# A change to a kernel

A Trainium2 kernel in Tile for eight cores. Each change is traced through the code before it is run; then its result is given, and at the end why.

## The reference

~~~python
import numpy as np
import jax
import jax.numpy as jnp
def _softmax(x, axis=-1):
    return jax.nn.softmax(x, axis=axis)
def _gelu(x):
    return jax.nn.gelu(x, approximate=True)
def _silu(x):
    return jax.nn.silu(x)
def _sigmoid(x):
    return jax.nn.sigmoid(x)
def _layernorm(x, axis=-1, eps=1e-05):
    m = jnp.mean(x, axis=axis, keepdims=True)
    v = jnp.var(x, axis=axis, keepdims=True)
    return (x - m) / jnp.sqrt(v + eps)
def _scatter_add(tgt, idx, src, axis=0):
    return tgt.at[idx].add(src)
def _segment_sum(src, seg, n):
    return jax.ops.segment_sum(src, seg, n)
kernel_name = 'mk_prb_d1_jaxref_r8_3d9be5'
def setup_float32(seed: int=0):
    np.random.seed(seed)
    _w = jnp.asarray
    def _L0_attn_setup():
        import jax, jax.numpy as jnp
        import numpy as np
        HEADS = 16
        key = jax.random.key(0)
        k1, k2, k3, k4 = jax.random.split(key, 4)
        C, T, E = (8, 512, 128)
        D = E // HEADS
        x = jax.random.normal(k1, (C, T, E), dtype=jnp.float32)
        Wq = jax.random.normal(k2, (D, D), dtype=jnp.float32) * (1.0 / np.sqrt(D))
        Wk = jax.random.normal(k3, (D, D), dtype=jnp.float32) * (1.0 / np.sqrt(D))
        Wv = jax.random.normal(k4, (D, D), dtype=jnp.float32) * (1.0 / np.sqrt(D))
        return {'x': x, 'Wq': Wq, 'Wk': Wk, 'Wv': Wv}
    _L0_attn_in = _L0_attn_setup()
    def _L0_ffn_setup():
        import jax, jax.numpy as jnp
        import numpy as np
        DIM = 128
        INTER = 176
        N_EXPERTS = 16
        TOPK = 2
        N_SHARED = 2
        SHARED_INTER = N_SHARED * INTER
        ROUTE_SCALE = 1.0
        key = jax.random.key(0)
        ks = jax.random.split(key, 16)
        s = 0.02
        return {'x': jax.random.normal(ks[0], (2, 256, DIM), dtype=jnp.float32), 'gate_w': jax.random.normal(ks[1], (DIM, N_EXPERTS), dtype=jnp.float32) * s, 'gate_b': jnp.zeros((N_EXPERTS,), dtype=jnp.float32), 'w1': jax.random.normal(ks[2], (N_EXPERTS, DIM, INTER), dtype=jnp.float32) * s, 'b1': jnp.zeros((N_EXPERTS, INTER), dtype=jnp.float32), 'w3': jax.random.normal(ks[3], (N_EXPERTS, DIM, INTER), dtype=jnp.float32) * s, 'b3': jnp.zeros((N_EXPERTS, INTER), dtype=jnp.float32), 'w2': jax.random.normal(ks[4], (N_EXPERTS, INTER, DIM), dtype=jnp.float32) * s, 'b2': jnp.zeros((N_EXPERTS, DIM), dtype=jnp.float32), 'sw1': jax.random.normal(ks[5], (DIM, SHARED_INTER), dtype=jnp.float32) * s, 'sb1': jax.random.normal(ks[6], (SHARED_INTER,), dtype=jnp.float32) * s, 'sw3': jax.random.normal(ks[7], (DIM, SHARED_INTER), dtype=jnp.float32) * s, 'sb3': jax.random.normal(ks[8], (SHARED_INTER,), dtype=jnp.float32) * s, 'sw2': jax.random.normal(ks[9], (SHARED_INTER, DIM), dtype=jnp.float32) * s, 'sb2': jax.random.normal(ks[10], (DIM,), dtype=jnp.float32) * s}
    _L0_ffn_in = _L0_ffn_setup()
    _d = {'L0_attn_x': _L0_attn_in['x'], 'L0_attn_Wq': _L0_attn_in['Wq'], 'L0_attn_Wk': _L0_attn_in['Wk'], 'L0_attn_Wv': _L0_attn_in['Wv'], 'L0_ffn_gate_w': _L0_ffn_in['gate_w'], 'L0_ffn_gate_b': _L0_ffn_in['gate_b'], 'L0_ffn_w1': _L0_ffn_in['w1'], 'L0_ffn_b1': _L0_ffn_in['b1'], 'L0_ffn_w3': _L0_ffn_in['w3'], 'L0_ffn_b3': _L0_ffn_in['b3'], 'L0_ffn_w2': _L0_ffn_in['w2'], 'L0_ffn_b2': _L0_ffn_in['b2'], 'L0_ffn_sw1': _L0_ffn_in['sw1'], 'L0_ffn_sb1': _L0_ffn_in['sb1'], 'L0_ffn_sw3': _L0_ffn_in['sw3'], 'L0_ffn_sb3': _L0_ffn_in['sb3'], 'L0_ffn_sw2': _L0_ffn_in['sw2'], 'L0_ffn_sb2': _L0_ffn_in['sb2']}
    _x0 = _d['L0_attn_x']
    _d['L0_attn_x'] = jax.random.normal(jax.random.fold_in(jax.random.key(0), 1), (16, 256, 128), dtype=_x0.dtype)
    del _x0
    return _d
def reference_float32(L0_attn_x, L0_attn_Wq, L0_attn_Wk, L0_attn_Wv, L0_ffn_gate_w, L0_ffn_gate_b, L0_ffn_w1, L0_ffn_b1, L0_ffn_w3, L0_ffn_b3, L0_ffn_w2, L0_ffn_b2, L0_ffn_sw1, L0_ffn_sb1, L0_ffn_sw3, L0_ffn_sb3, L0_ffn_sw2, L0_ffn_sb2):
    def _L0_attn_ref(x, Wq, Wk, Wv):
        import jax, jax.numpy as jnp
        import numpy as np
        HEADS = 16
        C, T, E = x.shape
        H = HEADS
        D = E // H
        xr = x.reshape(C, T, H, D)
        q = jnp.einsum('cthd,ed->cthe', xr, Wq)
        k = jnp.einsum('cthd,ed->cthe', xr, Wk)
        v = jnp.einsum('cthd,ed->cthe', xr, Wv)
        diag_scores = jnp.einsum('cthd,cthd->cth', q, k) / jnp.sqrt(jnp.asarray(E, x.dtype))
        probs = jax.nn.softmax(diag_scores, axis=0)
        vsum = v.sum(axis=1)
        attn = probs[..., None] * vsum[:, None, :, :]
        return attn.reshape(C, T, E)
    def _L0_ffn_ref(x, gate_w, gate_b, w1, b1, w3, b3, w2, b2, sw1, sb1, sw3, sb3, sw2, sb2):
        import jax, jax.numpy as jnp
        import numpy as np
        DIM = 128
        INTER = 176
        N_EXPERTS = 16
        TOPK = 2
        N_SHARED = 2
        SHARED_INTER = N_SHARED * INTER
        ROUTE_SCALE = 1.0
        shape = x.shape
        xf = x.reshape(-1, DIM)
        logits = xf @ gate_w + gate_b
        scores = jax.nn.softmax(logits.astype(jnp.float32), axis=-1)
        top_vals, top_idx = jax.lax.top_k(scores, TOPK)
        weights = (top_vals * ROUTE_SCALE).astype(x.dtype)
        cw = (jax.nn.one_hot(top_idx, N_EXPERTS, dtype=x.dtype) * weights[..., None]).sum(axis=1)
        h = jnp.einsum('td,edh->teh', xf, w1) + b1
        g = jnp.einsum('td,edh->teh', xf, w3) + b3
        a = jax.nn.silu(h) * g
        y = jnp.einsum('teh,ehd,te->td', a, w2, cw) + cw @ b2
        z = jax.nn.silu(xf @ sw1 + sb1) * (xf @ sw3 + sb3) @ sw2 + sb2
        return (y + z).reshape(shape)
    x = L0_attn_x
    xn = _layernorm(x, axis=-1)
    x = x + _L0_attn_ref(xn, L0_attn_Wq, L0_attn_Wk, L0_attn_Wv) + _L0_ffn_ref(xn, L0_ffn_gate_w, L0_ffn_gate_b, L0_ffn_w1, L0_ffn_b1, L0_ffn_w3, L0_ffn_b3, L0_ffn_w2, L0_ffn_b2, L0_ffn_sw1, L0_ffn_sb1, L0_ffn_sw3, L0_ffn_sb3, L0_ffn_sw2, L0_ffn_sb2)
    return x
_drawn_inputs = setup_float32
def setup_float32(seed=0):
    import zlib
    import numpy as np
    out = dict(_drawn_inputs(seed))
    spreads = {'L0_ffn_gate_b': (0.0, 0.8),
     'L0_ffn_b1': (0.0, 0.8),
     'L0_ffn_b3': (0.0, 0.8),
     'L0_ffn_b2': (0.0, 0.8)}
    factors = {'L0_ffn_gate_w': 7.468,
     'L0_ffn_w1': 8.0,
     'L0_ffn_w3': 8.0,
     'L0_ffn_w2': 8.0,
     'L0_ffn_sw1': 8.0,
     'L0_ffn_sb1': 8.0,
     'L0_ffn_sw3': 8.0,
     'L0_ffn_sb3': 8.0,
     'L0_ffn_sw2': 8.0,
     'L0_ffn_sb2': 18.143}
    for name, (base, spread) in spreads.items():
        noise = np.random.default_rng([zlib.crc32(name.encode()), seed]).standard_normal(out[name].shape)
        drawn = base * np.exp(spread * noise) if base else spread * noise
        out[name] = jnp.asarray(drawn.astype(out[name].dtype))
    for name, factor in factors.items():
        out[name] = (out[name] * factor).astype(out[name].dtype)
    return out
def setup_inputs():
    return {k: jnp.asarray(v).astype(jnp.bfloat16) for k, v in setup_float32(0).items()}
def reference(**inputs):
    out = reference_float32(**{k: v.astype(jnp.float32) for k, v in inputs.items()})
    return jax.tree.map(lambda v: v.astype(jnp.bfloat16), out)
~~~

## The kernel

This version passes the check below.

~~~python
from contextlib import ExitStack
import numpy as np
import ml_dtypes
import concourse.bass as bass
import concourse.tile as tile
from concourse import mybir
from concourse.replica_groups import (
    PhysicalAddress,
    get_dma_mask_from_physical,
    logical_to_physical_core_id,
)
BF = mybir.dt.bfloat16
F32 = mybir.dt.float32
ALU = mybir.AluOpType
ACTF = mybir.ActivationFunctionType
AX = mybir.AxisListType
GROUPS = [list(range(8))]
NG, NJ = 2, 11
SHW = [112, 112, 128]
N_SH = 3
N_T = N_SH + NG * NJ
VIA_ACT = {4, 7, 9, 12, 14, 17, 19, 22}
ON_DVE = {1, 3, 5, 8, 10, 13, 15, 18, 20, 21}
def input_shard_spec():
    return {"L0_attn_x": (None, ("core_a", "core_b", "hbm"), None)}
def _consts():
    p = np.arange(128)
    c16 = (p[:, None] // 8 == np.arange(16)[None, :]).astype(np.float64)
    a = np.concatenate([np.eye(128), c16], axis=1)
    hs = np.zeros((128, 4, 4, 16))
    he = np.zeros((128, 4, 128))
    for q in range(4):
        hs[:, q, q, :] = c16
        he[16 * q:16 * q + 16, q, :] = c16.T
    r16 = np.zeros((128, 128))
    r16[:16] = c16.T
    i8 = np.zeros((128, 128))
    i8[:8] = np.tile(np.eye(8), (1, 16))
    e8 = np.zeros((128, 2, 128))
    for g in range(2):
        e8[np.arange(128) // 16 + 8 * g, g, np.arange(128)] = 1.0
    c = np.concatenate([r16, i8, e8.reshape(128, 256)], axis=1)[:16]
    b = np.concatenate([hs.reshape(128, 256), he.reshape(128, 512)], axis=1)
    return [m.astype(ml_dtypes.bfloat16) for m in (a, b, c)]
def kernel(tc, ins, outs):
    nc = tc.nc
    V, S, G, T = nc.vector, nc.scalar, nc.gpsimd, nc.tensor
    out = outs[0][:, :, :]
    ins = {k.removeprefix("L0_"): v[(slice(None),) * len(v.shape)] for k, v in ins.items()}
    ca_np, cb_np, cs_np = _consts()
    ca_d = nc.inline_tensor(ca_np, name="ca_const")
    cb_d = nc.inline_tensor(cb_np, name="cb_const")
    cs_d = nc.inline_tensor(cs_np, name="cs_const")
    x = ins["attn_x"]
    with (
        tc.sbuf_pool(name="w", bufs=1) as wp,
        tc.sbuf_pool(name="s", bufs=4) as sp,
        tc.sbuf_pool(name="a0", bufs=8) as a0p,
        tc.sbuf_pool(name="a", bufs=8) as ap_,
        tc.psum_pool(name="pm", bufs=2) as pm,
        tc.psum_pool(name="ph", bufs=2) as ph,
        tc.psum_pool(name="pg", bufs=3) as pg,
        tc.psum_pool(name="py", bufs=1) as py,
        ExitStack() as stack,
    ):
        sched = ExitStack()
        sched.enter_context(tc.manual_schedule())
        def sb(shape, dt, name):
            return wp.tile(shape, dt, name=name)
        x_sb = sb([128, 4, 128], BF, "x_sb")
        ca = sb([128, 144], BF, "ca")
        gw = sb([128, 16], BF, "gw")
        gb = sb([128, 16], BF, "gb")
        sw1 = sb([128, 352], BF, "sw1")
        sw3 = sb([128, 352], BF, "sw3")
        sbr = sb([128, 6], BF, "sbr")
        w1 = [sb([128, 8, 176], BF, f"w1_{g}") for g in range(NG)]
        w3 = [sb([128, 8, 176], BF, f"w3_{g}") for g in range(NG)]
        w2 = [sb([128, NJ, 128], BF, f"w2_{g}") for g in range(NG)]
        cb = sb([128, 768], BF, "cb")
        cs16 = sb([16, 512], BF, "cs16")
        wqkv = sb([8, 3, 128], BF, "wqkv")
        br = sb([128, 2, NG, NJ], BF, "br")
        sw2 = sb([128, 3, 128], BF, "sw2")
        b2 = sb([16, 128], BF, "b2")
        cwT = sb([16, 512], BF, "cwT")
        ident = ca[:, 0:128]
        c16 = ca[:, 128:144]
        hs = cb[:, 0:256].rearrange("p (q m) -> p q m", q=4)
        he = cb[0:64, 256:768]
        r16 = cs16[:, 0:128]
        i8 = cs16[0:8, 128:256]
        e8 = cs16[:, 256:512].rearrange("e (g p) -> e g p", g=2)
        SY = nc.sync
        def windows(v, row):
            return bass.AP(v.tensor, v.offset, [[row, 128], [112 * row, 3], [1, row]])
        def load_w13(g):
            SY.dma_start(out=w1[g][:], in_=ins["ffn_w1"][8 * g:8 * g + 8].rearrange("e d h -> d e h"))
            SY.dma_start(out=w3[g][:], in_=ins["ffn_w3"][8 * g:8 * g + 8].rearrange("e d h -> d e h"))
        def load_w2(g):
            SY.dma_start(out=w2[g][:].rearrange("p j d -> p (j d)"),
                         in_=ins["ffn_w2"][8 * g:8 * g + 8].rearrange("e h d -> (e h d)").rearrange("(p f) -> p f", p=128))
        SY.dma_start(out=x_sb[:].rearrange("p q d -> p (q d)"), in_=x.rearrange("c (t q) d -> (c t) (q d)", q=4))
        S.dma_start(out=ca[:], in_=ca_d[:, :])
        S.dma_start(out=gw[:], in_=ins["ffn_gate_w"])
        S.dma_start(out=gb[:], in_=ins["ffn_gate_b"][None, :].to_broadcast([128, 16]))
        SY.dma_start(out=sw1[:], in_=ins["ffn_sw1"])
        SY.dma_start(out=sw3[:], in_=ins["ffn_sw3"])
        load_w13(0)
        SY.dma_start(out=cs16[:], in_=cs_d[:, :])
        SY.dma_start(out=sw2[:], in_=windows(ins["ffn_sw2"], 128))
        SY.dma_start(out=sw2[112:113, 0, :], in_=ins["ffn_sb2"][None, :])
        load_w2(0)
        SY.dma_start(out=cb[:], in_=cb_d[:, :])
        load_w13(1)
        load_w2(1)
        for k, nm in enumerate(("ffn_sb1", "ffn_sb3")):
            G.dma_start(out=sbr[:, 3 * k:3 * k + 3], in_=windows(ins[nm], 1).rearrange("p j o -> p (j o)"), allow_slow_non_contiguous=True)
        for k, nm in enumerate(("ffn_b1", "ffn_b3")):
            G.dma_start(out=br[:, k, :, :], in_=ins[nm].flatten().rearrange("(g p j) -> p g j", g=NG, j=NJ))
        for k, nm in enumerate(("attn_Wq", "attn_Wk", "attn_Wv")):
            G.dma_start(out=wqkv[:, k, :].rearrange("e (h d) -> e h d", h=16), in_=ins[nm][:, None, :].to_broadcast([8, 16, 8]))
        G.dma_start(out=b2[:], in_=ins["ffn_b2"])
        rstd = sb([128, 4], F32, "rstd")
        mv = sb([128, 4, 2], F32, "mv")
        eps = sb([128, 1], F32, "eps")
        ones = sb([128, 512], BF, "ones")
        V.memset(ones[:], 1.0)
        V.memset(eps[:], 1e-5)
        warm = sb([128, 1], F32, "warm")
        S.activation(out=warm[:], in_=eps[:], func=ACTF.Sqrt)
        dummy = pm.tile([128, 512], F32, name="dummy", tag="pm")
        def keep_warm(n, width=512):
            for _ in range(n):
                T.matmul(out=dummy[:, 0:width], lhsT=ones[:, 0:128], rhs=ones[:, 0:width], start=True, stop=True)
        st = sb([128, 4, 6], F32, "st")
        xn = sb([128, 4, 128], BF, "xn")
        xT = sb([128, 512], BF, "xT")
        cs = sb([128, 16], F32, "cs")
        lg = sb([128, 4, 16], F32, "lg")
        xnT = sb([128, 512], BF, "xnT")
        bc = lambda a: a.to_broadcast([128, 4, 16])
        keep_warm(5)
        for q in range(4):
            V.bn_stats(out=st[:, q, :], in_=x_sb[:, q, :])
        for q in range(4):
            V.bn_aggr(out=mv[:, q, :], in_=st[:, q, :])
        pxT = ph.tile([128, 512], BF, name="pxT", tag="h")
        for q in range(4):
            T.transpose(out=pxT[:, 128 * q:128 * q + 128], in_=x_sb[:, q, :], identity=ident)
        plg = pg.tile([128, 5, 16], F32, name="plg", tag="g")
        T.matmul(out=plg[:, 4, :], lhsT=ones[:, 0:128], rhs=gw[:], start=True, stop=True)
        keep_warm(2)
        S.activation(out=rstd[:], in_=mv[:, :, 1], func=ACTF.Sqrt, bias=eps[:], scale=1.0)
        S.copy(out=xT[:], in_=pxT[:])
        S.activation(out=warm[:], in_=eps[:], func=ACTF.Silu)
        V.tensor_copy(out=cs[:], in_=plg[:, 4, :])
        V.tensor_tensor(out=lg[:], in0=bc(cs[:, None, :]), in1=bc(mv[:, :, 0:1]), op=ALU.mult)
        V.reciprocal(out=rstd[:], in_=rstd[:])
        G.tensor_scalar(out=xn[:, 3, :], in0=x_sb[:, 3, :], scalar1=mv[:, 3, 0:1], scalar2=rstd[:, 3:4], op0=ALU.subtract, op1=ALU.mult)
        for q in range(3):
            V.tensor_scalar(out=xn[:, q, :], in0=x_sb[:, q, :], scalar1=mv[:, q, 0:1], scalar2=rstd[:, q:q + 1], op0=ALU.subtract, op1=ALU.mult)
        for q in range(4):
            T.matmul(out=plg[:, q, :], lhsT=xT[:, 128 * q:128 * q + 128], rhs=gw[:], start=True, stop=True)
        keep_warm(1)
        pxn = ph.tile([128, 512], BF, name="pxn", tag="h")
        for q in range(4):
            T.transpose(out=pxn[:, 128 * q:128 * q + 128], in_=xn[:, q, :], identity=ident)
        V.tensor_copy(out=xnT[:, 0:256], in_=pxn[:, 0:256])
        V.tensor_copy(out=xnT[:, 256:512], in_=pxn[:, 256:512])
        V.tensor_tensor(out=lg[:], in0=plg[:, 0:4, :], in1=lg[:], op=ALU.subtract)
        V.tensor_tensor(out=lg[:], in0=lg[:], in1=bc(rstd[:, :, None]), op=ALU.mult)
        V.tensor_tensor(out=lg[:], in0=lg[:], in1=bc(gb[:, None, :]), op=ALU.add)
        yacc = py.tile([128, 4, 128], F32, name="yacc")
        yflat = yacc[:].rearrange("p q d -> p (q d)")
        T.matmul(out=yflat, lhsT=ident, rhs=x_sb[:].rearrange("p q d -> p (q d)"), start=True, stop=False, skip_group_check=True)
        sbr32 = sb([128, 6], F32, "sbr32")
        br32 = sb([128, 2, NG, NJ], F32, "br32")
        G.tensor_copy(out=sbr32[:], in_=sbr[:])
        G.tensor_copy(out=br32[:], in_=br[:])
        gath = sb([128, 8, 512], BF, "gath")
        G.memset(gath[:].rearrange("p r f -> p (r f)").bitcast(F32), 0.0)
        tiles = {}
        w1f = [w[:].rearrange("d e h -> d (e h)").rearrange("d (p j) -> d p j", j=NJ) for w in w1]
        w3f = [w[:].rearrange("d e h -> d (e h)").rearrange("d (p j) -> d p j", j=NJ) for w in w3]
        cwB = [sb([128, 512], BF, f"cwB{g}") for g in range(NG)]
        def wts(i):
            if i < N_SH:
                m = SHW[i]
                return sw1[:, 112 * i:112 * i + m], sw3[:, 112 * i:112 * i + m], sbr32[0:m, i:i + 1], sbr32[0:m, 3 + i:4 + i], m
            g, j = divmod(i - N_SH, NJ)
            return w1f[g][:, :, j], w3f[g][:, :, j], br32[:, 0, g, j:j + 1], br32[:, 1, g, j:j + 1], 128
        def pe_hg(i):
            l1, l3, _, _, m = wts(i)
            h = ph.tile([128, 512], F32, name="h", tag="h")
            g = pg.tile([128, 512], F32, name="g", tag="g")
            T.matmul(out=h[0:m, :], lhsT=l1, rhs=xnT[:], start=True, stop=True)
            T.matmul(out=g[0:m, :], lhsT=l3, rhs=xnT[:], start=True, stop=True)
            tiles[i] = dict(h=h, g=g, m=m)
        def act_part(i):
            t = tiles[i]
            _, _, b1, b3, m = wts(i)
            t["s"] = s = sp.tile([128, 512], BF, name="s", tag="s")
            S.activation(out=s[0:m, :], in_=t["h"][0:m, :], func=ACTF.Silu, bias=b1, scale=1.0)
            if i in VIA_ACT:
                t["gs"] = gs = sp.tile([128, 512], BF, name="gs", tag="gs")
                S.activation(out=gs[:], in_=t["g"][:], func=ACTF.Identity, bias=b3, scale=1.0)
        def dve_part(i):
            t = tiles[i]
            _, _, b1, b3, m = wts(i)
            t["a0"] = a0 = a0p.tile([128, 512], BF, name="a0", tag="a0")
            if i == 0:
                V.memset(a0[96:128, :], 1.0)
            if i in VIA_ACT:
                V.tensor_tensor(out=a0[:], in0=t["gs"][:], in1=t["s"][:], op=ALU.mult)
            else:
                V.scalar_tensor_tensor(out=a0[0:m, :], in0=t["g"][0:m, :], scalar=b3, in1=t["s"][0:m, :], op0=ALU.add, op1=ALU.mult)
            if i < N_SH:
                t["a"] = a0
        def weigh(i):
            t = tiles[i]
            g, j = divmod(i - N_SH, NJ)
            t["a"] = a = ap_.tile([128, 512], BF, name="a", tag="a")
            eng = V if (i - N_SH) in ON_DVE else G
            eng.tensor_tensor(out=a[:], in0=t["a0"][:], in1=cwB[g][:], op=ALU.mult)
        def pe_y(i, last=False):
            a = tiles[i]["a"]
            if i < N_SH:
                k = (113, 112, 128)[i]
                rhs = sw2[0:k, i, :]
            else:
                g, j = divmod(i - N_SH, NJ)
                k, rhs = 128, w2[g][:, j, :]
            for q in range(4):
                T.matmul(out=yacc[:, q, :], lhsT=a[0:k, 128 * q:128 * q + 128], rhs=rhs, start=False, stop=last, skip_group_check=True)
        pe_hg(0)
        act_part(0)
        m8 = sb([128, 4, 8], F32, "m8")
        for q in range(4):
            V.max(out=m8[:, q, :], in_=lg[:, q, :])
        zz = sb([128, 4, 16], F32, "zz")
        msk = sb([128, 4, 16], F32, "msk")
        th = sb([128, 4, 16], F32, "th")
        dn = sb([128, 4, 16], F32, "dn")
        zs = sb([128, 4], F32, "zs")
        cw = sb([128, 4, 16], BF, "cw")
        V.tensor_tensor(out=zz[:], in0=lg[:], in1=bc(m8[:, :, 0:1]), op=ALU.subtract)
        S.activation(out=th[:], in_=zz[:], func=ACTF.Tanh, scale=0.5)
        V.tensor_tensor(out=msk[:], in0=lg[:], in1=bc(m8[:, :, 1:2]), op=ALU.is_ge)
        pe_hg(1)
        act_part(1)
        V.tensor_scalar(out=dn[:], in0=th[:], scalar1=-1.0, scalar2=1.0, op0=ALU.mult, op1=ALU.add)
        V.reciprocal(out=dn[:], in_=dn[:])
        V.scalar_tensor_tensor(out=zz[:], in0=th[:], scalar=1.0, in1=dn[:], op0=ALU.add, op1=ALU.mult)
        V.tensor_reduce(out=zs[:], in_=zz[:], axis=AX.X, op=ALU.add)
        V.tensor_tensor(out=msk[:], in0=msk[:], in1=zz[:], op=ALU.mult)
        V.reciprocal(out=zs[:], in_=zs[:])
        V.tensor_tensor(out=cw[:], in0=msk[:], in1=bc(zs[:, :, None]), op=ALU.mult)
        dve_part(0)
        pe_hg(2)
        act_part(2)
        pcw = pm.tile([16, 512], BF, name="pcw", tag="pm")
        for q in range(4):
            T.transpose(out=pcw[:, 128 * q:128 * q + 128], in_=cw[:, q, :], identity=ident)
        S.copy(out=cwT[:], in_=pcw[:])
        for g in range(NG):
            pcb = pm.tile([128, 512], F32, name="pcb", tag="pm")
            T.matmul(out=pcb[:], lhsT=e8[:, g, :], rhs=cwT[:], start=True, stop=True)
            S.copy(out=cwB[g][:], in_=pcb[:])
            if g == 0:
                pe_hg(3)
                act_part(3)
        dve_part(1)
        dve_part(2)
        bdv = sb([128, 128], BF, "bdv")
        bdm = sb([128, 128], BF, "bdm")
        mask3 = c16[:, :, None].to_broadcast([128, 16, 8])
        h16 = lambda a: a.rearrange("p (h e) -> p h e", h=16)
        xsT = sb([128, 16], BF, "xsT")
        mine = sb([16, 128], BF, "mine")
        every = sb([16, 8, 128], BF, "every")
        vsb = sb([128, 128], BF, "vsb")
        prod = sb([128, 512], BF, "prod")
        amx = sb([64, 8], F32, "amx")
        asm = sb([64, 8], F32, "asm")
        sc = sb([64, 128], F32, "sc")
        ath = sb([64, 128], F32, "ath")
        adn = sb([64, 128], F32, "adn")
        pT = sb([64, 128], BF, "pT")
        att = sb([128, 4, 128], BF, "att")
        tcv = lambda a: a.rearrange("p (c t) -> p t c", c=16)
        ctv = lambda a: a.rearrange("p (c t) -> p c t", c=16)
        b64 = lambda a: a[:, None, :].to_broadcast([64, 16, 8])
        hold = {}
        def v1():
            p = pm.tile([128, 2, 128], F32, name="pbd", tag="pm")
            T.matmul(out=p[:, 0, :], lhsT=wqkv[:, 2, :], rhs=i8, start=True, stop=True)
            T.matmul(out=p[:, 1, :], lhsT=wqkv[:, 0, :], rhs=wqkv[:, 1, :], start=True, stop=True)
            q_ = pm.tile([128, 16], F32, name="pxs", tag="pm")
            for q in range(4):
                T.matmul(out=q_[:], lhsT=xn[:, q, :], rhs=c16, start=q == 0, stop=q == 3)
            V.tensor_tensor(out=h16(bdv[:]), in0=h16(p[:, 0, :]), in1=mask3, op=ALU.mult)
            V.tensor_tensor(out=h16(bdm[:]), in0=h16(p[:, 1, :]), in1=mask3, op=ALU.mult)
            S.copy(out=xsT[:], in_=q_[:])
        def v2():
            p = pm.tile([16, 128], F32, name="pvs", tag="pm")
            T.matmul(out=p[:], lhsT=xsT[:], rhs=bdv[:], start=True, stop=True)
            S.copy(out=mine[:], in_=p[:])
        def v3():
            cc.remote_dma_broadcast_einops(every[:], mine[:], remote_sem=vrecv, repeat="R p f -> S p R f")
            cc.wait_inc(vrecv, 16, acquire=[every[:]])
        def u1():
            p = pm.tile([128, 512], F32, name="pu", tag="pm")
            T.matmul(out=p[:], lhsT=bdm[:], rhs=xnT[:], start=True, stop=True)
            V.tensor_tensor(out=prod[:], in0=p[:], in1=xnT[:], op=ALU.mult)
        def u2():
            p = hold["sc"] = pm.tile([64, 128], F32, name="psc", tag="pm")
            for q in range(4):
                T.matmul(out=p[:], lhsT=hs[:, q, :], rhs=prod[:, 128 * q:128 * q + 128], start=q == 0, stop=q == 3)
            V.tensor_reduce(out=amx[:], in_=tcv(p[:]), axis=AX.X, op=ALU.max)
            V.tensor_tensor(out=ctv(sc[:]), in0=ctv(p[:]), in1=b64(amx[:]), op=ALU.subtract)
            S.activation(out=ath[:], in_=sc[:], func=ACTF.Tanh, scale=float(0.5 / np.sqrt(128.0)))
        def u3():
            V.tensor_scalar(out=adn[:], in0=ath[:], scalar1=-1.0, scalar2=1.0, op0=ALU.mult, op1=ALU.add)
            V.reciprocal(out=adn[:], in_=adn[:])
            V.scalar_tensor_tensor(out=sc[:], in0=ath[:], scalar=1.0, in1=adn[:], op0=ALU.add, op1=ALU.mult)
        def u4():
            V.tensor_reduce(out=asm[:], in_=tcv(sc[:]), axis=AX.X, op=ALU.add)
            V.reciprocal(out=asm[:], in_=asm[:])
            V.tensor_tensor(out=ctv(pT[:]), in0=ctv(sc[:]), in1=b64(asm[:]), op=ALU.mult)
        def v4():
            p = pm.tile([128, 128], F32, name="pvb", tag="pm")
            for r in range(8):
                T.matmul(out=p[:], lhsT=r16, rhs=every[:, r, :], start=r == 0, stop=r == 7)
            S.copy(out=vsb[:], in_=p[:])
        def u5():
            p = pm.tile([128, 512], F32, name="ppr", tag="pm")
            T.matmul(out=p[:], lhsT=pT[:], rhs=he, start=True, stop=True)
            V.tensor_tensor(out=att[:], in0=p[:].rearrange("p (q d) -> p q d", q=4), in1=vsb[:, None, :].to_broadcast([128, 4, 128]), op=ALU.mult)
        def u6():
            T.matmul(out=yflat, lhsT=ident, rhs=att[:].rearrange("p q d -> p (q d)"), start=False, stop=False, skip_group_check=True)
        def b2_add():
            for q in range(4):
                T.matmul(out=yacc[:, q, :], lhsT=cwT[:, 128 * q:128 * q + 128], rhs=b2[:], start=False, stop=False, skip_group_check=True)
        def open_cc():
            nonlocal cc, vrecv, recv, recv2
            cc = stack.enter_context(tc.collective(replica_groups=GROUPS, shared_outs=[every[:], gath[:]], sems=3))
            vrecv, recv, recv2 = cc.sems
        cc = vrecv = recv = recv2 = None
        open_cc()
        side = {5: [v1], 6: [v2], 7: [v3], 8: [u1], 10: [u2], 11: [u3], 13: [u4], 15: [v4], 16: [u5], 17: [b2_add], 18: [u6]}
        ready = []
        for i in range(3):
            ready.append((i + 4, i))
        due_w = {}
        for i in range(4, N_T + 8):
            if i < N_T:
                pe_hg(i)
                act_part(i)
            for f in side.get(i, []):
                f()
            k = i - 1
            if N_SH <= k < N_T:
                dve_part(k)
                due_w.setdefault(max(i + (1 if (k - N_SH) in ON_DVE else 0), 7 if (k - N_SH) in ON_DVE else 0), []).append(k)
                ready.append((max(i + 3, 9), k))
            for w in due_w.pop(i, []):
                weigh(w)
            for r in [r for r in ready if r[0] <= i]:
                ready.remove(r)
                pe_y(r[1], last=r[1] == N_T - 1)
        assert not ready and not due_w
        yo = sb([128, 512], BF, "yo")
        S.copy(out=yo[:, 0:256], in_=yflat[:, 0:256])
        V.tensor_copy(out=yo[:, 256:512], in_=yflat[:, 256:512])
        sched.close()
        nc.sync.dma_start(out=out[:, 0:32, :].rearrange("c (t q) d -> c t (q d)", q=4), in_=yo[:])
        for arm in tc.SwitchCoreId([mybir.EngineType.Pool], n=128):
            rank = arm.logical % 8
            base = arm.logical - rank
            node4 = arm.pa.node_id
            dst = logical_to_physical_core_id(base, node4)
            total = [0, 0]
            for r in range(1, 8):
                far = r >= 4
                mask = get_dma_mask_from_physical(logical_to_physical_core_id(base + r, node4), dst)
                total[far] += bin(mask).count("1")
                if r == rank:
                    pa = PhysicalAddress.from_phys(dst)
                    cc.remote_dma(gath[:, r, :], yo[:], remote_sem=(recv, recv2)[far], pid=pa.pnc, routing_id=pa.rid, dma_engine_mask=mask)
            if rank == 0:
                cc.wait_inc(recv, total[0], acquire=[gath[:, 1:4, :]])
                cc.wait_inc(recv2, total[1], acquire=[gath[:, 4:8, :]])
        stack.close()
        for r, eng in zip(range(1, 8), (nc.sync, nc.scalar, nc.gpsimd, nc.sync, nc.gpsimd, nc.scalar, nc.gpsimd)):
            eng.dma_start(out=out[:, 32 * r:32 * r + 32, :].rearrange("c (t q) d -> c t (q d)", q=4), in_=gath[:, r, :])
~~~

## The check

Each version is built for the chip and then run in the instruction-level simulator with its race detector on. The run must end, and the outputs must be finite and agree with the reference within bounds. A version can fail by a data race, a semaphore race, a deadlock, NaN or inf, wrong values, a read of memory that it has not written, or a refusal by the build. The simulator fills memory that was never written with NaN and refuses most reads of bytes that still belong to an earlier tile. Tile gives a tile its slot at its first write; tiles of one tag take their slots in the order in which the code first writes them, while other ready work may be reordered; a deadlock over slots is found when the kernel is built. The race detector takes semaphore waits and drains, with what follows from them, as order. Queue order serves between TensorE's matmuls and transposes, except in the row-tile case below; on another engine it does not order a compute instruction's write after an earlier compute instruction's read, whatever the distance. It also counts as data races, when nothing orders them, two engines on one PSUM bank and 32-partition quadrant, reads included; two matmuls from different row tiles of one tiling mode into one bank and quadrant; and two Pool instructions in which different Q7 cores both read or both write the same 16 partitions, the cores being counted from each operand's start partition. A wait on an engine's compute instruction covers its earlier compute instructions. Most reads of SBUF or PSUM bytes last written under another tensor's name are refused, padding included.

## Change 1, to the kernel above

~~~diff
--- before.py
+++ after.py
@@ -19,8 +19,8 @@
 SHW = [112, 112, 128]
 N_SH = 3
 N_T = N_SH + NG * NJ
-VIA_ACT = {4, 7, 9, 12, 14, 17, 19, 22}
-ON_DVE = {1, 3, 5, 8, 10, 13, 15, 18, 20, 21}
+VIA_ACT = {0, 1, 5, 7, 9, 12, 14, 16, 18, 21}
+ON_DVE = {3, 6, 9, 12, 15, 18, 20, 21}
 def input_shard_spec():
     return {"L0_attn_x": (None, ("core_a", "core_b", "hbm"), None)}
 def _consts():
@@ -82,8 +82,8 @@
         wqkv = sb([8, 3, 128], BF, "wqkv")
         br = sb([128, 2, NG, NJ], BF, "br")
         sw2 = sb([128, 3, 128], BF, "sw2")
-        b2 = sb([16, 128], BF, "b2")
-        cwT = sb([16, 512], BF, "cwT")
+        b2 = sb([33, 128], BF, "b2")
+        cwT = sb([33, 512], BF, "cwT")
         ident = ca[:, 0:128]
         c16 = ca[:, 128:144]
         hs = cb[:, 0:256].rearrange("p (q m) -> p q m", q=4)
@@ -94,39 +94,44 @@
         SY = nc.sync
         def windows(v, row):
             return bass.AP(v.tensor, v.offset, [[row, 128], [112 * row, 3], [1, row]])
-        def load_w13(g):
+        def load_w1(g):
             SY.dma_start(out=w1[g][:], in_=ins["ffn_w1"][8 * g:8 * g + 8].rearrange("e d h -> d e h"))
+        def load_w3(g):
             SY.dma_start(out=w3[g][:], in_=ins["ffn_w3"][8 * g:8 * g + 8].rearrange("e d h -> d e h"))
         def load_w2(g):
             SY.dma_start(out=w2[g][:].rearrange("p j d -> p (j d)"),
                          in_=ins["ffn_w2"][8 * g:8 * g + 8].rearrange("e h d -> (e h d)").rearrange("(p f) -> p f", p=128))
         SY.dma_start(out=x_sb[:].rearrange("p q d -> p (q d)"), in_=x.rearrange("c (t q) d -> (c t) (q d)", q=4))
         S.dma_start(out=ca[:], in_=ca_d[:, :])
-        S.dma_start(out=gw[:], in_=ins["ffn_gate_w"])
-        S.dma_start(out=gb[:], in_=ins["ffn_gate_b"][None, :].to_broadcast([128, 16]))
+        SY.dma_start(out=gw[:], in_=ins["ffn_gate_w"])
+        load_w1(0)
         SY.dma_start(out=sw1[:], in_=ins["ffn_sw1"])
         SY.dma_start(out=sw3[:], in_=ins["ffn_sw3"])
-        load_w13(0)
+        load_w3(0)
+        SY.dma_start(out=sw2[:], in_=windows(ins["ffn_sw2"], 128))
+        load_w2(0)
         SY.dma_start(out=cs16[:], in_=cs_d[:, :])
-        SY.dma_start(out=sw2[:], in_=windows(ins["ffn_sw2"], 128))
-        SY.dma_start(out=sw2[112:113, 0, :], in_=ins["ffn_sb2"][None, :])
-        load_w2(0)
         SY.dma_start(out=cb[:], in_=cb_d[:, :])
-        load_w13(1)
+        load_w1(1)
+        load_w3(1)
         load_w2(1)
         for k, nm in enumerate(("ffn_sb1", "ffn_sb3")):
             G.dma_start(out=sbr[:, 3 * k:3 * k + 3], in_=windows(ins[nm], 1).rearrange("p j o -> p (j o)"), allow_slow_non_contiguous=True)
         for k, nm in enumerate(("ffn_b1", "ffn_b3")):
             G.dma_start(out=br[:, k, :, :], in_=ins[nm].flatten().rearrange("(g p j) -> p g j", g=NG, j=NJ))
+        G.dma_start(out=gb[:], in_=ins["ffn_gate_b"][None, :].to_broadcast([128, 16]))
         for k, nm in enumerate(("attn_Wq", "attn_Wk", "attn_Wv")):
             G.dma_start(out=wqkv[:, k, :].rearrange("e (h d) -> e h d", h=16), in_=ins[nm][:, None, :].to_broadcast([8, 16, 8]))
-        G.dma_start(out=b2[:], in_=ins["ffn_b2"])
+        G.dma_start(out=b2[0:16, :], in_=ins["ffn_b2"])
+        G.dma_start(out=b2[32:33, :], in_=ins["ffn_sb2"][None, :])
         rstd = sb([128, 4], F32, "rstd")
         mv = sb([128, 4, 2], F32, "mv")
         eps = sb([128, 1], F32, "eps")
         ones = sb([128, 512], BF, "ones")
         V.memset(ones[:], 1.0)
         V.memset(eps[:], 1e-5)
+        V.memset(b2[:], 0.0)
+        V.memset(cwT[:], 1.0)
         warm = sb([128, 1], F32, "warm")
         S.activation(out=warm[:], in_=eps[:], func=ACTF.Sqrt)
         dummy = pm.tile([128, 512], F32, name="dummy", tag="pm")
@@ -157,8 +162,7 @@
         V.tensor_copy(out=cs[:], in_=plg[:, 4, :])
         V.tensor_tensor(out=lg[:], in0=bc(cs[:, None, :]), in1=bc(mv[:, :, 0:1]), op=ALU.mult)
         V.reciprocal(out=rstd[:], in_=rstd[:])
-        G.tensor_scalar(out=xn[:, 3, :], in0=x_sb[:, 3, :], scalar1=mv[:, 3, 0:1], scalar2=rstd[:, 3:4], op0=ALU.subtract, op1=ALU.mult)
-        for q in range(3):
+        for q in range(4):
             V.tensor_scalar(out=xn[:, q, :], in0=x_sb[:, q, :], scalar1=mv[:, q, 0:1], scalar2=rstd[:, q:q + 1], op0=ALU.subtract, op1=ALU.mult)
         for q in range(4):
             T.matmul(out=plg[:, q, :], lhsT=xT[:, 128 * q:128 * q + 128], rhs=gw[:], start=True, stop=True)
@@ -167,7 +171,7 @@
         for q in range(4):
             T.transpose(out=pxn[:, 128 * q:128 * q + 128], in_=xn[:, q, :], identity=ident)
         V.tensor_copy(out=xnT[:, 0:256], in_=pxn[:, 0:256])
-        V.tensor_copy(out=xnT[:, 256:512], in_=pxn[:, 256:512])
+        S.copy(out=xnT[:, 256:512], in_=pxn[:, 256:512])
         V.tensor_tensor(out=lg[:], in0=plg[:, 0:4, :], in1=lg[:], op=ALU.subtract)
         V.tensor_tensor(out=lg[:], in0=lg[:], in1=bc(rstd[:, :, None]), op=ALU.mult)
         V.tensor_tensor(out=lg[:], in0=lg[:], in1=bc(gb[:, None, :]), op=ALU.add)
@@ -197,27 +201,35 @@
             T.matmul(out=h[0:m, :], lhsT=l1, rhs=xnT[:], start=True, stop=True)
             T.matmul(out=g[0:m, :], lhsT=l3, rhs=xnT[:], start=True, stop=True)
             tiles[i] = dict(h=h, g=g, m=m)
+        def cuts(i):
+            return (slice(0, 256), slice(256, 512)) if i == N_T - 1 else (slice(0, 512),)
         def act_part(i):
             t = tiles[i]
             _, _, b1, b3, m = wts(i)
             t["s"] = s = sp.tile([128, 512], BF, name="s", tag="s")
-            S.activation(out=s[0:m, :], in_=t["h"][0:m, :], func=ACTF.Silu, bias=b1, scale=1.0)
+            for c in cuts(i):
+                S.activation(out=s[0:m, c], in_=t["h"][0:m, c], func=ACTF.Silu, bias=b1, scale=1.0)
             if i in VIA_ACT:
                 t["gs"] = gs = sp.tile([128, 512], BF, name="gs", tag="gs")
-                S.activation(out=gs[:], in_=t["g"][:], func=ACTF.Identity, bias=b3, scale=1.0)
+                S.activation(out=gs[0:m, :], in_=t["g"][0:m, :], func=ACTF.Identity, bias=b3, scale=1.0)
         def dve_part(i):
             t = tiles[i]
             _, _, b1, b3, m = wts(i)
             t["a0"] = a0 = a0p.tile([128, 512], BF, name="a0", tag="a0")
-            if i == 0:
-                V.memset(a0[96:128, :], 1.0)
-            if i in VIA_ACT:
-                V.tensor_tensor(out=a0[:], in0=t["gs"][:], in1=t["s"][:], op=ALU.mult)
-            else:
-                V.scalar_tensor_tensor(out=a0[0:m, :], in0=t["g"][0:m, :], scalar=b3, in1=t["s"][0:m, :], op0=ALU.add, op1=ALU.mult)
             if i < N_SH:
                 t["a"] = a0
+            if i == N_T - 1:
+                t["a"] = ap_.tile([128, 512], BF, name="a", tag="a")
+            for c in cuts(i):
+                if i in VIA_ACT:
+                    V.tensor_tensor(out=a0[0:m, c], in0=t["gs"][0:m, c], in1=t["s"][0:m, c], op=ALU.mult)
+                else:
+                    V.scalar_tensor_tensor(out=a0[0:m, c], in0=t["g"][0:m, c], scalar=b3, in1=t["s"][0:m, c], op0=ALU.add, op1=ALU.mult)
+                if i == N_T - 1:
+                    V.tensor_tensor(out=t["a"][:, c], in0=a0[:, c], in1=cwB[NG - 1][:, c], op=ALU.mult)
         def weigh(i):
+            if i == N_T - 1:
+                return
             t = tiles[i]
             g, j = divmod(i - N_SH, NJ)
             t["a"] = a = ap_.tile([128, 512], BF, name="a", tag="a")
@@ -226,8 +238,7 @@
         def pe_y(i, last=False):
             a = tiles[i]["a"]
             if i < N_SH:
-                k = (113, 112, 128)[i]
-                rhs = sw2[0:k, i, :]
+                k, rhs = SHW[i], sw2[0:SHW[i], i, :]
             else:
                 g, j = divmod(i - N_SH, NJ)
                 k, rhs = 128, w2[g][:, j, :]
@@ -235,6 +246,9 @@
                 T.matmul(out=yacc[:, q, :], lhsT=a[0:k, 128 * q:128 * q + 128], rhs=rhs, start=False, stop=last, skip_group_check=True)
         pe_hg(0)
         act_part(0)
+        pe_hg(1)
+        pe_hg(2)
+        keep_warm(2)
         m8 = sb([128, 4, 8], F32, "m8")
         for q in range(4):
             V.max(out=m8[:, q, :], in_=lg[:, q, :])
@@ -247,31 +261,32 @@
         V.tensor_tensor(out=zz[:], in0=lg[:], in1=bc(m8[:, :, 0:1]), op=ALU.subtract)
         S.activation(out=th[:], in_=zz[:], func=ACTF.Tanh, scale=0.5)
         V.tensor_tensor(out=msk[:], in0=lg[:], in1=bc(m8[:, :, 1:2]), op=ALU.is_ge)
-        pe_hg(1)
         act_part(1)
+        act_part(2)
+        dve_part(0)
         V.tensor_scalar(out=dn[:], in0=th[:], scalar1=-1.0, scalar2=1.0, op0=ALU.mult, op1=ALU.add)
         V.reciprocal(out=dn[:], in_=dn[:])
         V.scalar_tensor_tensor(out=zz[:], in0=th[:], scalar=1.0, in1=dn[:], op0=ALU.add, op1=ALU.mult)
         V.tensor_reduce(out=zs[:], in_=zz[:], axis=AX.X, op=ALU.add)
         V.tensor_tensor(out=msk[:], in0=msk[:], in1=zz[:], op=ALU.mult)
         V.reciprocal(out=zs[:], in_=zs[:])
-        V.tensor_tensor(out=cw[:], in0=msk[:], in1=bc(zs[:, :, None]), op=ALU.mult)
-        dve_part(0)
-        pe_hg(2)
-        act_part(2)
-        pcw = pm.tile([16, 512], BF, name="pcw", tag="pm")
-        for q in range(4):
-            T.transpose(out=pcw[:, 128 * q:128 * q + 128], in_=cw[:, q, :], identity=ident)
-        S.copy(out=cwT[:], in_=pcw[:])
-        for g in range(NG):
-            pcb = pm.tile([128, 512], F32, name="pcb", tag="pm")
-            T.matmul(out=pcb[:], lhsT=e8[:, g, :], rhs=cwT[:], start=True, stop=True)
-            S.copy(out=cwB[g][:], in_=pcb[:])
-            if g == 0:
-                pe_hg(3)
-                act_part(3)
+        cwx = [sb([128, 4, 8, 16], BF, f"cwx{g}") for g in range(NG)]
+        wide = [128, 4, 8, 16]
+        V.tensor_tensor(out=cwx[0][:], in0=msk[:, :, 0:8, None].to_broadcast(wide), in1=zs[:, :, None, None].to_broadcast(wide), op=ALU.mult)
+        G.tensor_tensor(out=cw[:], in0=msk[:], in1=bc(zs[:, :, None]), op=ALU.mult)
+        G.tensor_copy(out=cwx[1][:], in_=cw[:, :, 8:16, None].to_broadcast(wide))
         dve_part(1)
         dve_part(2)
+        def cw_tile(g):
+            pcb = pm.tile([128, 512], F32, name="pcb", tag="pm")
+            for q in range(4):
+                T.matmul(out=pcb[:, 128 * q:128 * q + 128], lhsT=cwx[g][:, q, :, :].rearrange("t e p -> t (e p)"), rhs=ident, start=True, stop=True)
+            S.copy(out=cwB[g][:], in_=pcb[:])
+        def cw_t():
+            pcw = pm.tile([16, 512], BF, name="pcw", tag="pm")
+            for q in range(4):
+                T.transpose(out=pcw[:, 128 * q:128 * q + 128], in_=cw[:, q, :], identity=ident)
+            S.copy(out=cwT[0:16, :], in_=pcw[:])
         bdv = sb([128, 128], BF, "bdv")
         bdm = sb([128, 128], BF, "bdm")
         mask3 = c16[:, :, None].to_broadcast([128, 16, 8])
@@ -348,12 +363,11 @@
             vrecv, recv, recv2 = cc.sems
         cc = vrecv = recv = recv2 = None
         open_cc()
-        side = {5: [v1], 6: [v2], 7: [v3], 8: [u1], 10: [u2], 11: [u3], 13: [u4], 15: [v4], 16: [u5], 17: [b2_add], 18: [u6]}
-        ready = []
-        for i in range(3):
-            ready.append((i + 4, i))
+        side = {4: [lambda: cw_tile(0)], 6: [v1], 7: [v2], 8: [v3], 9: [u1], 10: [lambda: cw_tile(1)], 11: [u2], 12: [u3], 14: [u4], 15: [cw_t],
+                17: [v4], 18: [u5], 19: [b2_add], 20: [u6]}
+        ready = [(i + 5, i) for i in range(3)]
         due_w = {}
-        for i in range(4, N_T + 8):
+        for i in range(3, N_T + 8):
             if i < N_T:
                 pe_hg(i)
                 act_part(i)
@@ -362,17 +376,17 @@
             k = i - 1
             if N_SH <= k < N_T:
                 dve_part(k)
-                due_w.setdefault(max(i + (1 if (k - N_SH) in ON_DVE else 0), 7 if (k - N_SH) in ON_DVE else 0), []).append(k)
-                ready.append((max(i + 3, 9), k))
+                due_w.setdefault(max(i + ((k - N_SH) in ON_DVE and k < N_T - 1), 5), []).append(k)
+                ready.append((max(i + 3, 8) if k < N_T - 1 else i, k))
             for w in due_w.pop(i, []):
                 weigh(w)
-            for r in [r for r in ready if r[0] <= i]:
+            for r in [r for r in ready if r[0] <= i or i == N_T]:
                 ready.remove(r)
                 pe_y(r[1], last=r[1] == N_T - 1)
         assert not ready and not due_w
         yo = sb([128, 512], BF, "yo")
         S.copy(out=yo[:, 0:256], in_=yflat[:, 0:256])
-        V.tensor_copy(out=yo[:, 256:512], in_=yflat[:, 256:512])
+        S.copy(out=yo[:, 256:512], in_=yflat[:, 256:512])
         sched.close()
         nc.sync.dma_start(out=out[:, 0:32, :].rearrange("c (t q) d -> c t (q d)", q=4), in_=yo[:])
         for arm in tc.SwitchCoreId([mybir.EngineType.Pool], n=128):
~~~

### Trace

1. Hunks in order.
 - `VIA_ACT` gains 0, 1, 5, 16, 18, 21 and loses 4, 17, 19, 22; `ON_DVE` gains 6, 9, 12 and loses 1, 5, 8, 10, 13. Routing of `g` reads and weighing.
 - `b2` and `cwT` grow from 16 to 33 partitions.
 - Loads: `load_w13` split, queue order changed, `gw` on SY, `gb` on Pool, the `sw2[112:113]` bias row removed, `b2[0:16]` and `b2[32:33]` loaded on Pool.
 - `V.memset(b2[:], 0.0)` and `V.memset(cwT[:], 1.0)` added.
 - `xn[:, 3]` on VectorE; second half of `xnT` by ScalarE.
 - `cuts`, `act_part`, `dve_part`, `weigh`, `pe_y`: last tile in halves, weighed inside `dve_part`; K=112 for tile 0.
 - `pe_hg(1)`, `pe_hg(2)`, `keep_warm(2)` moved early; `cwx`, `cw_tile`, `cw_t` replace the `e8` path.
 - `side`, `ready`, `due_w` changed; the loop starts at 3; the second half of `yo` by ScalarE.

2. Routing and the shared tiles. For i=0, `gs[0:m]` is written from `g[0:112]` with `b3 = sbr32[0:112, 3:4]`; `dve_part(0)` reads `gs[0:m]` and `s[0:m]` and writes `a0[0:112]`. Does `pe_y(0)` still read row 112? It uses `k = SHW[0]` = 112 and `sw2[0:112, 0, :]`, so the missing ones row and missing `sw2` row are not read. Tile 1 also stops at 112. The shared bias `sb2` must now come entirely from `b2[32:33]` through `b2_add`.

3. `b2`, in program order:
 `G.dma_start(out=b2[0:16, :], in_=ins["ffn_b2"])`
 `G.dma_start(out=b2[32:33, :], in_=ins["ffn_sb2"][None, :])`
 then, after the `ones` and `eps` memsets,
 `V.memset(b2[:], 0.0)`.
 Rows 16 to 31 need zeros, because `cwT` holds 1.0 there. But does the memset run before or after the loads? Tile takes dependencies from the order of the code: the memset overlaps both DMA destinations, so it is a write after a write and waits for their completion. It covers all 33 partitions and all 128 columns. After it, rows 0 to 15 and row 32 are zero. `b2` appears afterwards only as `rhs=b2[:]` in `b2_add`; no later line reloads it. The wait closes the race, and at the same time fixes the losing order.

4. Could the wait hang? The Pool DMAs depend on nothing that VectorE produces, so VectorE only starts later. No cycle.

5. `cwT`: `V.memset(cwT[:], 1.0)` comes first and `cw_t` writes `cwT[0:16]` at i=15, later in the code. Rows 0 to 15 hold the weights, rows 16 to 32 hold 1.0. At i=19 `b2_add` multiplies 33 rows by `b2`. With intended contents this gives cw @ b2 + sb2; with the contents from step 3 it adds exactly 0. That order is right for `cwT` and wrong for `b2`.

6. Size of the loss. The reference adds `cw @ b2` with `b2` of spread 0.8, and `sb2` of spread 0.02·18.143 ≈ 0.36. The missing terms are a few tenths on most elements. A rough estimate of the output, from `x`, attention and the scaled FFN, is a spread of several units, so the error is several percent of the spread. Finite, and far above bf16 rounding.

7. `xnT` halves: VectorE and ScalarE read `pxn`, one bank, all quadrants. Would they collide? Both are reads of one tile, and Tile serializes two engines on one bank of a tensor. Closed. Both `yo` halves now sit on ScalarE.

8. The `h` and `g` slots. `ph` has 2: pxT, pxn, h0, h1, h2. h2 takes h0's slot, freed by `act_part(0)`, issued before `pe_hg(2)`. `pg` has 3: plg, g0, g1, g2. g2 takes plg's slot, whose last reader, the `lg` subtract, comes earlier. At i=3, h3 needs `act_part(1)` and g3 needs g0 read by the Identity of `act_part(0)`; at i=4, g4 needs g1, also read by ScalarE; at i=5, g5 needs g2, read by `dve_part(2)` ahead of the loop. ScalarE's order is act 0, Tanh, act 1, act 2, act 3; the Tanh waits for `zz`, which depends on none of the later ones. No cycle.

9. `pm` slots: dummy and then pcb at i=4; pbd at 6 takes dummy, whose last matmul is in `keep_warm(2)` before the loop; pxs takes pcb after its `S.copy`. At i=10 pcb follows pu, and psc follows at 11. Each reader is issued beside its tile.

10. `cw_tile`. `cwx[0]` is [128, 4, 8, 16], three free dims, VectorE with SBUF operands. The matmul with `lhsT` = 128 tokens × (e p) and `rhs=ident` gives out[16e+p, t] = cw[t, e], and `w1f` places expert e on partitions 16e to 16e+15. For g=1 Pool copies `cw[:, :, 8:16]`; its read follows Pool's write of `cw` on the same partitions, with Tile's dependency. Four `start=True` matmuls in one bank cover disjoint columns and nothing accumulates there; the Trainium skill's PSUM page says `first_mm` clears bits, not data. Closed.

11. Weighing. k=3, j=0: due at max(4, 5)=5, after `cwB[0]` was written at i=4. k=14, j=11: due 15, after `cwB[1]` at 10. `a0` has 8 slots: a0 of tile 8, at i=9, takes tile 0's slot, freed by `pe_y(0)` at i=5.

12. The end. k=23, j=20 is in `ON_DVE`, due 25. At i=25 `dve_part(24)` writes its `a` first, then `weigh(23)` writes a23. a24 is the 21st `a` and takes a15's slot, whose `pe_y` was issued at 19; a23 takes a16's, issued at 20. `weigh(24)` returns. At i = N_T = 25 all remaining `pe_y` run in list order, 24 last with `stop`. Both halves of `a` are written before. Closed.

13. Removed pieces: the `e8` matmuls go together with their only readers, and `cs16` still feeds `r16` and `i8`. `gb` on Pool is ordered before the `lg` add. The new `cwx` tiles take 2 KiB per partition in all; growth is small.

14. Weighing: the schedule, slots and banks close, and the build has no visible objection. The one fault is certain on every schedule that keeps Tile's dependencies: `V.memset(b2[:], 0.0)` wipes both loaded biases, so `b2_add` adds nothing. The forecast is a run that ends with finite outputs lacking `cw @ b2 + sb2`, out of bounds against the reference.

Verdict before the run: it gives wrong values (chance of passing: 4 in 100).

### Result

The version gave wrong values.

~~~text
AssertionError: relative error 7.914633e-02 > 2e-2
assert 0.0791463341347574 < 0.02
~~~

## Trying a fix

Step 3 found this fault: `V.memset(b2[:], 0.0)` stands after both loads of `b2`, so `b2_add` adds zero. The relative error 7.914633e-02 against the bound 2e-2 fits step 6's several percent for the missing `cw @ b2 + sb2`. The memset has to precede both loads.

~~~diff
--- before.py
+++ after.py
@@ -123,4 +123,5 @@
         for k, nm in enumerate(("attn_Wq", "attn_Wk", "attn_Wv")):
             G.dma_start(out=wqkv[:, k, :].rearrange("e (h d) -> e h d", h=16), in_=ins[nm][:, None, :].to_broadcast([8, 16, 8]))
+        V.memset(b2[:], 0.0)
         G.dma_start(out=b2[0:16, :], in_=ins["ffn_b2"])
         G.dma_start(out=b2[32:33, :], in_=ins["ffn_sb2"][None, :])
@@ -131,5 +132,4 @@
         V.memset(ones[:], 1.0)
         V.memset(eps[:], 1e-5)
-        V.memset(b2[:], 0.0)
         V.memset(cwT[:], 1.0)
         warm = sb([128, 1], F32, "warm")
~~~

With the memset first, each bias load is a later write that waits for VectorE, so rows 0 to 15 and row 32 keep the loaded values and rows 16 to 31 stay zero. The 33-row product then gives `cw @ b2 + sb2`. The memset waits on nothing, so no cycle arises, and no space is added. The remaining risk is a smaller value error that the missing biases hid. Chance of passing: 93 in 100.

The patched version passed the check.

The pass confirms the cause: with `V.memset(b2[:], 0.0)` ahead of both loads, the outputs come within the bound, and no second fault shows in the simulator; the patched version was not run on a chip. The patch cures the fault and keeps the whole change. It gives up only the freedom of the two `b2` loads to start before VectorE's fill. `cwT` needs no mending, since its fill already precedes `cw_t`.

## Why change 1 failed

Tile takes its order from the code, write after write included, so a fill that stands after the loads it overlaps waits for them and then erases them without a race. Before the change `b2` had 16 rows, all loaded, and no fill; `sb2` had its own path through `sw2[112:113, 0, :]` and the ones row in `a0`.

A chip would give wrong values too (not run): the code's own order zeroes the biases.

The trace in hindsight. The forecast was right. Step 3 decided it, and step 5 carried the zeros to `b2_add`. Step 1 says that `keep_warm(2)` moved early, but the diff adds a new call and the earlier `keep_warm(2)` stays. Two indices are misnamed. Step 11's "k=14, j=11" is false: `divmod(i - N_SH, NJ)` gives g=1, j=0, and 11 is the flat index `k - N_SH`. Step 12's "k=23, j=20" is false likewise: g=1, j=9, flat index 20. The due trips 15 and 25 stand, since `ON_DVE` is tested on the flat index. Step 6's output spread of "several units" was an estimate; the measured error agrees with its "several percent". The first run ended in a value error, not a hang, which bears out step 4; the patched version no longer has that wait. Its pass, with only the fill of `b2` moved, bears out what steps 7 to 12 say of hangs, refusals and races, for the simulator.

To carry over. When a change adds a fill to a buffer that is also loaded in parts, check that the fill stands before the loads in the code: under Tile a later overlapping write is ordered after them and wins, without any race.
